# A change to a kernel

A Trainium2 kernel in Tile. Each change is traced through the code before it is run; then its result is given, and at the end why.

## The inputs

The reference program's inputs, by name, type and shape:

~~~text
x: float32 [4, 64, 256, 256]
L0_conv_z: float32 [1, 256, 33]
L0_conv_Xw1: float32 [33, 64]
L0_conv_Xb1: float32 [64]
L0_conv_Xw2: float32 [64, 64]
L0_conv_Xb2: float32 [64]
L0_conv_Xw3: float32 [64, 64]
L0_conv_Xb3: float32 [64]
L0_conv_Xwo: float32 [64, 64]
L0_conv_Xfreq: float32 [1, 64]
L0_conv_Yw1: float32 [33, 64]
L0_conv_Yb1: float32 [64]
L0_conv_Yw2: float32 [64, 64]
L0_conv_Yb2: float32 [64]
L0_conv_Yw3: float32 [64, 64]
L0_conv_Yb3: float32 [64]
L0_conv_Ywo: float32 [64, 64]
L0_conv_Yfreq: float32 [1, 64]
L0_conv_bias: float32 [64]
~~~

## The kernel

This version passes the check below.

~~~python
import math
from contextlib import ExitStack
import concourse.bass as bass
import concourse.tile as tile
from concourse import mybir
from concourse.masks import make_identity
from concourse._compat import with_exitstack
F32 = mybir.dt.float32
I32 = mybir.dt.int32
AF = mybir.ActivationFunctionType
ALU = mybir.AluOpType
AX = mybir.AxisListType
AFTER = mybir.DependencyInfo(mybir.DependencyClass.Sync, mybir.DependencyReason.DATA)
NB, C, L = 4, 64, 256
P, H2 = 128, 2
EMB, ORDER = 33, 64
PIX = L * L
CG = 8
HP = P // 2
STEP = 9
NJ = 29
NSAMP = (NB * PIX + STEP - 1) // STEP
EPS = 0.01
N_ITER = 5
GW = P + L
FP = 4096
TP1 = 6.28125
TP2 = 2.0 * math.pi - TP1
MAGIC = 12582912.0
@with_exitstack
def conv_whiten_kernel(ctx: ExitStack, tc: tile.TileContext, a: dict, out: bass.AP):
    nc = tc.nc
    x = a["x"]
    const = ctx.enter_context(tc.tile_pool(name="const", bufs=1))
    xpool = ctx.enter_context(tc.tile_pool(name="xpool", bufs=4))
    epool = ctx.enter_context(tc.tile_pool(name="epool", bufs=2))
    spool = ctx.enter_context(tc.tile_pool(name="spool", bufs=NB))
    tpool = ctx.enter_context(tc.tile_pool(name="tpool", bufs=3))
    o1pool = ctx.enter_context(tc.tile_pool(name="o1pool", bufs=4))
    dram = ctx.enter_context(tc.tile_pool(name="dram", bufs=1, space=bass.MemoryType.DRAM))
    psA = ctx.enter_context(tc.tile_pool(name="psA", bufs=8, space=bass.MemoryType.PSUM))
    y_d = [dram.tile([H2 * C, PIX // H2], F32, tag=f"y{n}", name=f"y_d{n}") for n in range(NB)]
    g_d = dram.tile([P, GW], F32, tag="g", name="g_d")
    g0_d = dram.tile([2, GW], F32, tag="g0", name="g0_d")
    scratch = epool.tile([P, 16, L], F32, tag="extra", name="scratch")
    zw = scratch[0:EMB, 13:15, :].rearrange("p a w -> p (a w)")[:, 0 : L + P]
    nc.sync.dma_start(out=zw, in_=a["zw"])
    cols = const.tile([P, 4], F32, tag="cols", name="cols")
    nc.scalar.dma_start(out=cols, in_=a["cols"])
    bf = const.tile([P, 3], F32, tag="bf", name="bf")
    nc.vector.memset(bf[:, 0:1], 0.0)
    nc.scalar.activation(bf[:, 1:2], bf[:, 0:1], AF.Sin)
    wbd = scratch[:, 0:2, :].rearrange("p a w -> p (a w)")[:, 0 : 3 * P]
    nc.sync.dma_start(out=wbd, in_=a["wbd"])
    decay = scratch[:, 15, :]
    mask = const.tile([P, NB, H2, STEP], I32, tag="mask", name="mask")
    bias = const.tile([P, C], F32, tag="bias", name="bias")
    def load_x(t, g, n, c):
        nc.sync.dma_start(
            out=t[:, c : c + 2],
            in_=x[n, g][:, c : c + 2],
        )
    steps = [(g, n) for g in range(C // CG - 2) for n in range(NB)]
    steps += [(g, n) for n in range(NB) for g in range(C // CG - 2, C // CG)]
    x_tiles = [xpool.tile([P, CG, H2, L], F32, tag="in", name=f"x{u}") for u in range(4)]
    for c in range(0, CG, 2):
        load_x(x_tiles[0], *steps[0], c)
        if c == 0:
            nc.sync.dma_start(out=decay, in_=a["decay"])
    nc.sync.dma_start(out=mask, in_=a["mask"])
    nc.sync.dma_start(out=bias, in_=a["bias"].partition_broadcast(P))
    ident = const.tile([P, P], F32, tag="ident", name="ident")
    make_identity(nc, ident)
    samp = []
    for n in range(NB):
        t = spool.tile([P, FP], F32, tag="samp", name=f"samp{n}")
        samp.append(
            t[:, 0 : H2 * NJ * (C + 1)].rearrange("p (b j c) -> p b j c", b=H2, j=NJ)
        )
        nc.gpsimd.memset(samp[n][:, :, :, C : C + 1], 1.0)
        nc.gpsimd.memset(samp[n][:, :, NJ - 1, 0:C], 0.0)
    rows = const.tile([P, STEP], F32, tag="rows", name="rows")
    nc.gpsimd.tensor_copy(rows, mask[:, NB - 1, 0, :])
    pick = const.tile([P, STEP, P], F32, tag="pick", name="pick")
    for s in range(STEP):
        nc.gpsimd.tensor_scalar(pick[:, s, :], ident, rows[:, s : s + 1], None, ALU.mult)
    taps = scratch[:, 11:13, :].rearrange("p a w -> p (a w)")[:, 0:GW]
    nc.gpsimd.memset(taps[:, L:GW], 0.0)
    freq = cols[:, 3:4]
    nc.vector.tensor_scalar(bf, cols[:, 0:3], freq, None, ALU.mult)
    idle = o1pool.tile([P, H2 * L], F32, tag="o1", name="idle")
    nc.vector.memset(idle, 0.0)
    def busy(times):
        p = psA.tile([P, P], F32, tag="psA", name="busy")
        for _ in range(times):
            nc.tensor.matmul(p, lhsT=idle[:, 0:P], rhs=idle[:, P : 2 * P], start=True, stop=True)
    hs, wt = [zw[:, u * P : (u + 1) * P] for u in range(2)], zw[:, L : L + P]
    for i in range(3):
        for u in range(2):
            pm = psA.tile([P, P], F32, tag="psA", name=f"pm{i}_{u}")
            nc.tensor.matmul(pm, lhsT=wt, rhs=hs[u], start=True, stop=True)
            half = slice(u * P, (u + 1) * P)
            arg, k, nxt = (scratch[:, 2 + 3 * i + v, half] for v in range(3))
            nc.scalar.activation(arg, pm, AF.Identity, bias=bf[:, i : i + 1], scale=freq)
            nc.vector.tensor_scalar(k, arg, 1.0 / (2.0 * math.pi), MAGIC, ALU.mult, ALU.add)
            nc.vector.tensor_scalar(k, k, MAGIC, None, ALU.subtract)
            for part in (TP1, TP2):
                nc.vector.scalar_tensor_tensor(arg, k, -part, arg, ALU.mult, ALU.add)
            nc.vector.tensor_scalar(arg, arg, 3.1415925, -3.1415925, ALU.min, ALU.max)
            nc.scalar.activation(nxt, arg, AF.Sin)
            hs[u] = nxt
        wt = wbd[:, i * P : (i + 1) * P]
        busy((5, 10, 9)[i])
    for u in range(2):
        half = slice(u * P, (u + 1) * P)
        pf = psA.tile([P, P], F32, tag="psA", name=f"pf{u}")
        nc.tensor.matmul(pf, lhsT=wt, rhs=hs[u], start=True, stop=True)
        nc.vector.tensor_tensor(taps[:, half], pf, decay[:, half], ALU.mult)
    nc.sync.dma_start(out=g0_d, in_=taps[0:2])
    nc.scalar.dma_start(out=g_d, in_=taps)
    busy(20)
    def new_toeplitz(g):
        return tpool.tile([P, 2, CG, L], F32, tag="toep", name=f"toep_{g}")
    def load_toeplitz(t, g, f, half, lo=0, hi=CG):
        source, row = (g0_d, 0) if (g, f, lo) == (0, 0, 0) else (g_d, f * C + g * CG + lo)
        skip = 0 if f == half else HP
        nc.sync.dma_start(
            out=t[half * HP : (half + 1) * HP, f, lo:hi, skip:],
            in_=bass.AP(
                tensor=source.tensor,
                offset=source.offset + row * GW + skip,
                ap=[[1, HP], [GW, hi - lo], [1, L - skip]],
            ),
        )
    def toeplitz_products(units, ks):
        fence = {}
        for k in ks:
            w = HP if k == L // HP - 1 else P
            for u, unit in enumerate(units):
                ends = []
                for m in range(H2):
                    for q in range(0, P, w):
                        for low in range(2):
                            ps, src, t = unit[(k + low) % 2]
                            parts = slice(low * HP, (low + 1) * HP)
                            stop = HP * k - 1 if k else None
                            mm = nc.tensor.matmul(
                                ps[q : q + w, m, HP * k : L],
                                lhsT=src[parts, k // 2, m * P + q : m * P + q + w],
                                rhs=t[parts, : stop : -1] if k else t[parts, ::-1],
                                start=(k == ks[0] and m == 0),
                                stop=(k == ks[-1] and m == H2 - 1),
                                skip_group_check=True,
                            )
                            if m == 0 and k != ks[0]:
                                tc.add_manual_dep(
                                    mm.ins, fence[u].ins.name, AFTER, reason="row tiles"
                                )
                            if m == H2 - 1:
                                ends.append(mm.ins.name)
                if k != ks[-1]:
                    fence[u] = nc.gpsimd.nop()
                    for name in ends:
                        tc.add_manual_dep(fence[u].ins, name, AFTER, reason="row tiles")
    def toeplitz_alone(jobs, which):
        fence = {}
        for step in range(L // HP):
            for m in range(H2):
                for u, (ps, src, t) in enumerate(jobs):
                    k = step ^ u
                    low = (k + which) % 2
                    parts = slice(low * HP, (low + 1) * HP)
                    stop = HP * k - 1 if k else None
                    mm = nc.tensor.matmul(
                        ps[m][:, HP * k : L],
                        lhsT=src[parts, k // 2, m * P : (m + 1) * P],
                        rhs=t[parts, : stop : -1] if k else t[parts, ::-1],
                        start=(step == 0),
                        stop=(step == L // HP - 1),
                        skip_group_check=True,
                    )
                    if step:
                        tc.add_manual_dep(mm.ins, fence[m, u].ins.name, AFTER, reason="row tiles")
                    if step < L // HP - 1:
                        fence[m, u] = nc.gpsimd.nop()
                        tc.add_manual_dep(fence[m, u].ins, mm.ins.name, AFTER, reason="row tiles")
    def half_group(item, which):
        g, n, c, xt, o1s = item
        jobs = []
        for u in range(2):
            banks = [
                psA.tile([P, L], F32, tag="psA", name=f"ph{which}_{g}_{n}_{c + u}_{m}")
                for m in range(H2)
            ]
            jobs.append((banks, (o1s[u] if which else xt[:, c + u]), toep[g][:, which, c + u, :]))
        toeplitz_alone(jobs, which)
        if which == 0:
            for u in range(2):
                o1s.append(o1pool.tile([P, H2, L], F32, tag="o1", name=f"o1_{g}_{n}_{c + u}"))
        for m in range(H2):
            for u in range(2):
                ps = jobs[u][0][m]
                if which == 0:
                    copy = nc.vector.tensor_copy if u else nc.scalar.copy
                    for to, fr in ((slice(0, HP), slice(HP, P)), (slice(HP, P), slice(0, HP))):
                        copy(o1s[u][to, m], ps[fr])
                else:
                    ch = g * CG + c + u
                    nc.vector.scalar_tensor_tensor(
                        xt[:, c + u, m], xt[:, c + u, m], bias[:, ch : ch + 1], ps,
                        ALU.mult, ALU.add,
                    )
    def pack_by_pe(g, n, yt, cs):
        pk = psA.tile([P, H2, cs.stop - cs.start, NJ], F32, tag="psA", name=f"pk_{cs.start}")
        for s in range(STEP):
            for b in range(H2):
                nj = (L - s + STEP - 1) // STEP
                nc.tensor.matmul(
                    pk[:, b, :, 0:nj],
                    lhsT=pick[:, (s - b) % STEP, :],
                    rhs=yt[:, cs, b, s : s + STEP * (nj - 1) + 1 : STEP],
                    start=(s == 0 and b == 0),
                    stop=(s == STEP - 1 and b == H2 - 1),
                    skip_group_check=True,
                )
        dst = samp[n][:, :, :, g * CG + cs.start : g * CG + cs.stop]
        nc.scalar.copy(dst[:, 0], pk[:, 0].rearrange("p c j -> p j c"))
        copy = nc.vector.tensor_copy if cs.stop == CG else nc.scalar.copy
        copy(dst[:, 1], pk[:, 1].rearrange("p c j -> p j c"))
    def pack_ops(g, n, yt, cs):
        def op(s):
            nj = (L - s + STEP - 1) // STEP
            src = yt[:, cs, :, s : s + STEP * (nj - 1) + 1 : STEP].rearrange("p c b j -> p b j c")
            dst = samp[n][:, :, 0:nj, g * CG + cs.start : g * CG + cs.stop]
            m = mask[:, n, :, s : s + 1].unsqueeze(3).to_broadcast([P, H2, nj, cs.stop - cs.start])
            nc.vector.copy_predicated(dst, m, src)
        cost = 0.3 + 1.5e-3 * H2 * NJ * (cs.stop - cs.start)
        return [(cost, lambda s=s: op(s)) for s in range(STEP)]
    cov = const.tile([P, C + 1], F32, tag="cov", name="cov")
    nc.gpsimd.memset(cov, 0.0)
    def covariance(n):
        pc = psA.tile([P, C + 1], F32, tag="psA", name=f"pc{n}")
        for b in range(H2):
            for j in range(NJ):
                half = slice(C * (j % 2), C * (j % 2 + 1))
                nc.tensor.matmul(
                    pc[half],
                    lhsT=samp[n][:, b, j, 0:C],
                    rhs=samp[n][:, b, j, :],
                    start=(b == 0 and j < 2),
                    stop=(b == H2 - 1 and j >= NJ - 2),
                    skip_group_check=True,
                )
        nc.vector.scalar_tensor_tensor(cov, pc, 1.0 / NSAMP, cov, ALU.mult, ALU.add)
    pieces = [(n, q) for n in range(NB) for q in range(PIX // H2 // FP)]
    homes = [
        {"t": (tpool, "toep"), "s": (spool, "samp"), "i": (xpool, "in"), "e": (epool, "extra")}[k]
        for k in "eetssiistiits"
    ]
    def load_y(i):
        n, q = pieces[i]
        pool, tag = homes[i % len(homes)]
        t = pool.tile([P, FP], F32, tag=tag, name=f"yi_{n}_{q}")
        nc.sync.dma_start(out=t, in_=y_d[n][:, q * FP : (q + 1) * FP])
        return t
    def load_next():
        loaded[len(loaded)] = load_y(len(loaded))
    loaded = {}
    todo = []
    pending = []
    def bank(name):
        return psA.tile([P, H2, L], F32, tag="psA", name=name)
    blocks = {}
    for g in range(1, C // CG):
        first = 16 * g - 14 if g < C // CG - 1 else 16 * g - 22
        for part in range(8):
            k = first + (part * 12 // 8 if g < C // CG - 2 else part)
            blocks[k // 4, k % 4 * 2] = (g, part)
    early = {
        (26, 4): 1, (27, 0): 1, (27, 4): 1, (28, 0): 1, (29, 6): 1, (30, 2): 1, (31, 2): 1, (31, 4): 1, (31, 6): 1
    }
    orders = [list(range(L // HP)), list(reversed(range(L // HP)))]
    def pack(time=math.inf):
        while todo and time > 0:
            cost, op = todo.pop(0)
            op()
            time -= cost
    def group(first, second):
        units = []
        g1, n1, c1, x1, o1s1 = first
        g2, n2, c2, x2, o1s2 = second
        for u in range(2):
            job2 = (bank(f"p2_{g2}_{n2}_{c2 + u}"), o1s2[u], toep[g2][:, 1, c2 + u, :])
            job1 = (bank(f"p1_{g1}_{n1}_{c1 + u}"), x1[:, c1 + u], toep[g1][:, 0, c1 + u, :])
            units.append((job1, job2))
        toeplitz_products(units, orders[0])
        orders.reverse()
        for u in range(2):
            o1 = o1pool.tile([P, H2, L], F32, tag="o1", name=f"o1_{g1}_{n1}_{c1 + u}")
            for to, fr in ((slice(0, HP), slice(HP, P)), (slice(HP, P), slice(0, HP))):
                nc.scalar.copy(o1[to], units[u][0][0][fr])
            o1s1.append(o1)
            ch = g2 * CG + c2 + u
            nc.vector.scalar_tensor_tensor(
                x2[:, c2 + u], x2[:, c2 + u], bias[:, ch : ch + 1], units[u][1][0],
                ALU.mult, ALU.add,
            )
        pack(2.5)
        store(second)
    def store(second):
        g, n, c, yt, _ = second
        last = (g, n) == steps[-1]
        for b in range(H2):
            row = b * C + g * CG + c
            nc.sync.dma_start(
                out=y_d[n][row : row + 2, :].rearrange("c (p w) -> p c w", w=L),
                in_=yt[:, c : c + 2, b],
            )
        if last and c == CG // 2 - 2 or not last and c == CG - 2:
            todo.extend(pack_ops(g, n, yt, slice(0, c + 2)))
    spins = []
    def spin(times):
        p = psA.tile([P, P], F32, tag="psA", name=f"spin{len(spins)}")
        spins.append(p)
        for _ in range(times):
            nc.tensor.matmul(p, lhsT=ident, rhs=ident, start=True, stop=True)
    room = []
    def place(width, rows=P):
        if not room or room[-1][1] + width > H2 * L:
            t = o1pool.tile([P, H2 * L], F32, tag="o1", name=f"chain{len(room)}")
            room.append([t, 0])
        t, at = room[-1]
        room[-1][1] += width
        return t[0:rows, at : at + width]
    def product(lhsT, rhs, name):
        p = psA.tile([lhsT.shape[1], rhs.shape[1]], F32, tag="psA", name=name)
        nc.tensor.matmul(p, lhsT=lhsT, rhs=rhs, start=True, stop=True)
        return p
    def whitening(i15, ones):
        one_i15 = i15[:, 0]
        pd = product(fold, cov, "pd")
        A = place(C, rows=C)
        nc.vector.scalar_tensor_tensor(A, ident[0:C, 0:C], EPS, pd[:, 0:C], ALU.mult, ALU.add)
        mean = place(1, rows=C)
        nc.scalar.copy(mean, pd[:, C : C + 1])
        sq = place(C, rows=C)
        nc.vector.tensor_tensor(sq, A, A, ALU.mult)
        pa2 = product(A, A, "pa2")
        pn = product(ones, sq, "pn")
        A1b, A2a, A2b = (place(C, rows=C) for _ in range(3))
        nc.scalar.activation(A1b, A, AF.Copy, scale=-1.125)
        nc.scalar.activation(A2a, pa2, AF.Copy, scale=-0.125)
        nc.scalar.activation(A2b, pa2, AF.Copy, scale=0.75)
        ssq, hm, s0, r, r3, h, rn = (place(1) for _ in range(7))
        nc.vector.tensor_reduce(ssq, pn, AX.X, ALU.add)
        nc.scalar.activation(s0, ssq, AF.Sqrt)
        nc.vector.tensor_scalar(hm, ssq, -0.5, None, ALU.mult)
        Ah = place(C, rows=C)
        nc.vector.tensor_scalar(Ah, A, -0.5, None, ALU.mult)
        pa3 = product(A2a, A, "pa3")
        spin(7)
        nc.vector.reciprocal(r, s0)
        nc.vector.tensor_scalar(r3, r, r, r, ALU.mult, ALU.mult)
        nc.vector.tensor_scalar(h, r, 1.5, None, ALU.mult)
        nc.vector.scalar_tensor_tensor(rn, r3, hm, h, ALU.mult, ALU.add)
        s1 = place(1)
        nc.scalar.activation(s1, rn, AF.Sqrt)
        rn_c = rn[0:C]
        U, V = (place(C, rows=C) for _ in range(2))
        Ts, Ms, Zs, Qs = ([place(w, rows=C) for _ in range(2)] for w in (C, C, C + 1, C))
        nc.vector.scalar_tensor_tensor(U, pa3, rn_c, A2b, ALU.mult, ALU.add)
        nc.vector.scalar_tensor_tensor(V, U, rn_c, A1b, ALU.mult, ALU.add)
        T, M, Z = Ts[0], Ms[0], Zs[0]
        nc.vector.scalar_tensor_tensor(T, V, rn_c, one_i15, ALU.mult, ALU.add)
        nc.vector.tensor_scalar(M, V, rn_c, -2.0, ALU.mult, ALU.mult)
        r1, s2, rs, nrs = (place(1) for _ in range(4))
        steps_rs = [
            lambda: nc.vector.reciprocal(r1, s1),
            lambda: nc.vector.scalar_tensor_tensor(s2, rn, r1, s1, ALU.mult, ALU.add),
            lambda: nc.vector.tensor_scalar(rs, s2, 0.5, None, ALU.mult),
            lambda: nc.vector.tensor_scalar(nrs, s2, -0.5, None, ALU.mult),
        ]
        def next_z(k, T):
            pz = product(T, Zs[(k - 1) % 2], f"pz{k}")
            nc.scalar.copy(Zs[k % 2], pz)
        before = None
        for k in range(1, N_ITER - 1):
            pq = product(T, T, f"pq{k}")
            if before is not None:
                next_z(k - 1, before)
            spin(1)
            Q = Qs[k % 2]
            nc.vector.tensor_copy(Q, pq)
            pm = product(Q, M, f"pm_{k}")
            before = T
            if k == 1:
                nc.vector.scalar_tensor_tensor(Z[:, 0:C], Ah, rn_c, one_i15, ALU.mult, ALU.add)
                pzm = product(Z[:, 0:C], mean, "pzm")
                nc.scalar.copy(Z[:, C : C + 1], pzm)
            if k < N_ITER - 2:
                spin(1)
                T, M = Ts[k % 2], Ms[k % 2]
                nc.vector.scalar_tensor_tensor(T, pm, -0.5, one_i15, ALU.mult, ALU.add)
                nc.vector.tensor_copy(M, pm)
                for _ in range(2):
                    steps_rs.pop(0)()
            else:
                next_z(k, T)
                spin(1)
                T = place(2 * C, rows=C)
                nc.vector.scalar_tensor_tensor(
                    T.rearrange("p (u c) -> p u c", u=2),
                    pm.unsqueeze(1).to_broadcast([C, 2, C]), -0.5, i15, ALU.mult, ALU.add,
                )
        Z = Zs[(N_ITER - 2) % 2]
        pw = product(T, Z, "pw")
        W = place(C)
        nc.vector.tensor_scalar(W, pw[:, 0:C], rs, None, ALU.mult)
        shift = const.tile([P, 1], F32, tag="shift", name="shift")
        nc.scalar.activation(shift, pw[:, C : C + 1], AF.Copy, scale=nrs)
        return W, shift
    engines = mybir.EngineType
    with tc.manual_schedule(
        engines={engines.PE, engines.SP, engines.DVE, engines.Activation, engines.Pool}
    ):
        toep = {0: new_toeplitz(0)}
        for f, lo, hi in ((0, 0, 2), (0, 2, 4), (0, 4, 6), (1, 0, 2), (0, 6, 8), (1, 2, 4), (1, 4, 8)):
            for half in range(2):
                load_toeplitz(toep[0], 0, f, half, lo, hi)
        for c in range(0, CG, 2):
            load_x(x_tiles[1], *steps[1], c)
        for i, (g, n) in enumerate(steps):
            xt = x_tiles[i % 4]
            for c in range(0, CG, 2):
                item = (g, n, c, xt, [])
                if g == C // CG - 1 and n > 0 and c == 4:
                    covariance(n - 1)
                if len(pending) == 2:
                    group(item, pending.pop(0))
                else:
                    half_group(item, 0)
                pending.append(item)
                if i == 0 and c == 6:
                    fold = const.tile([P, C], F32, tag="fold", name="fold")
                    nc.vector.tensor_tensor(fold, ident[:, 0:C], ident[:, C:P], ALU.add)
                    nc.scalar.activation(bf[:, 0:1], samp[0][:, 0, 0, C : C + 1], AF.Sqrt)
                if i + 2 < len(steps):
                    load_x(x_tiles[(i + 2) % 4], *steps[i + 2], c)
                if (i, c) in blocks:
                    tg, part = blocks[i, c]
                    if part == 0:
                        toep[tg] = new_toeplitz(tg)
                    lo = part % 2 * CG // 2
                    load_toeplitz(toep[tg], tg, part // 4, part // 2 % 2, lo, lo + CG // 2)
                for _ in range(early.get((i, c), 0)):
                    load_next()
        g, n, c, yt, _ = pending[0]
        for item in pending:
            half_group(item, 1)
            pack(1.0)
            store(item)
        pack()
        i15 = place(2 * C, rows=C).rearrange("p (u c) -> p u c", u=2)
        for u in range(2):
            nc.vector.tensor_scalar(i15[:, u], ident[0:C, 0:C], 1.5, None, ALU.mult)
        ones = place(P, rows=C)
        nc.gpsimd.memset(ones, 1.0)
        for lo in range(CG // 2, CG, 2):
            pack_by_pe(g, n, yt, slice(lo, lo + 2))
        covariance(NB - 1)
        while len(loaded) < len(homes):
            load_next()
        W, shift = whitening(i15, ones)
    halves = [slice(u * C, (u + 1) * C) for u in range(2)]
    for i, (n, q) in enumerate(pieces):
        yt = loaded.pop(i)
        o = out[n].rearrange("b c f -> (b c) f")[:, q * FP : (q + 1) * FP]
        part = FP if 1 < i < len(pieces) - 2 else FP // 4
        for w in range(FP // 1024):
            po = [
                psA.tile([P, 512], F32, tag="psA", name=f"po_{n}_{q}_{w}_{u}") for u in range(2)
            ]
            cols = [slice((2 * w + k) * 512, (2 * w + k + 1) * 512) for k in range(2)]
            for k in range(2):
                for u in range(2):
                    nc.tensor.matmul(
                        po[u][halves[k]], lhsT=W[halves[u]], rhs=yt[halves[u], cols[k]],
                        start=True, stop=True,
                    )
            for k in range(2):
                nc.scalar.activation(
                    yt[halves[0], cols[k]], po[0][halves[k]], AF.Identity, bias=shift[halves[k]]
                )
                nc.vector.tensor_scalar(
                    yt[halves[1], cols[k]], po[1][halves[k]], shift[halves[k]], None, ALU.add
                )
            end = (w + 1) * 1024
            if end % part == 0:
                nc.gpsimd.dma_start(out=o[:, end - part : end], in_=yt[:, end - part : end])
        if i + len(homes) < len(pieces):
            loaded[i + len(homes)] = load_y(i + len(homes))
def _constants():
    import numpy as np
    t = np.linspace(0.0, 1.0, L).astype(np.float32)
    lo, hi = math.log(0.01) / 1.5, math.log(0.01) / 0.3
    deltas = np.linspace(lo, hi, C).astype(np.float32)
    d = np.exp(-(t[None, :] * np.abs(deltas)[:, None]).astype(np.float64))
    decay = np.concatenate([d / (2 * L), d])[:, ::-1].astype(np.float32)
    p, n, b, s = np.ogrid[0:P, 0:NB, 0:H2, 0:STEP]
    mask = ((n * PIX + (b * P + p) * L + s) % STEP == 0).astype(np.int32)
    return {"decay": decay, "mask": mask}
def _laid_out(inputs):
    import numpy as np
    def of(name):
        return [np.asarray(inputs[f"L0_conv_{f}{name}"]) for f in "XY"]
    zw = np.concatenate([np.asarray(inputs["L0_conv_z"])[0, ::-1].T] + of("w1"), axis=1)
    cols = np.stack([np.concatenate(of(k), axis=-1).reshape(P) for k in ("b1", "b2", "b3", "freq")], 1)
    wbd = np.zeros((P, 3, P), np.float32)
    for i, k in enumerate(("w2", "w3", "wo")):
        for f, w in enumerate(of(k)):
            wbd[f * ORDER : (f + 1) * ORDER, i, f * ORDER : (f + 1) * ORDER] = w
    return {"zw": zw, "cols": cols, "wbd": wbd.reshape(P, 3 * P)}
def kernel(**inputs):
    import numpy as np
    import concourse.bacc as bacc
    from concourse.bass_utils import run_bass_kernel_spmd
    x = np.asarray(inputs["x"]).reshape(NB, C // CG, CG, H2, P, L).transpose(0, 1, 4, 2, 3, 5)
    given = {"x": x, "bias": inputs["L0_conv_bias"], **_laid_out(inputs)}
    given.update(_constants())
    nc = bacc.Bacc("TRN2", target_bir_lowering=False, num_devices=1, dynamic_dma_scratch_size=1024)
    arrays, aps = {}, {}
    for k, v in given.items():
        v = np.ascontiguousarray(v)
        arrays[f"in_{k}_dram"] = v
        aps[k] = nc.dram_tensor(
            f"in_{k}_dram", v.shape, mybir.dt.from_np(v.dtype), kind="ExternalInput"
        ).ap()
    out = nc.dram_tensor("out_0_dram", (NB, H2, C, PIX // H2), F32, kind="ExternalOutput").ap()
    with tile.TileContext(nc) as tc:
        conv_whiten_kernel(tc, aps, out)
    r = run_bass_kernel_spmd(nc, [arrays], core_ids=[0])
    y = np.asarray(r.results[0]["out_0_dram"]).reshape(NB, H2, C, PIX // H2)
    return np.ascontiguousarray(y.transpose(0, 2, 1, 3)).reshape(NB, C, L, L)
~~~

## The check

Each version is built for the chip and then run in the instruction-level simulator with its race detector on. The run must end, and the outputs must be finite and agree with the reference within bounds. A version can fail by a data race, a semaphore race, a deadlock, NaN or inf, wrong values, a read of memory that it has not written, or a refusal by the build. The simulator fills memory that was never written with NaN and refuses most reads of bytes that still belong to an earlier tile. Tile gives a tile its slot at its first write; tiles of one tag take their slots in the order in which the code first writes them, while other ready work may be reordered; a deadlock over slots is found when the kernel is built.

## Change 1, to the kernel above

~~~diff
--- before.py
+++ after.py
@@ -255,7 +255,7 @@
     pieces = [(n, q) for n in range(NB) for q in range(PIX // H2 // FP)]
     homes = [
         {"t": (tpool, "toep"), "s": (spool, "samp"), "i": (xpool, "in"), "e": (epool, "extra")}[k]
-        for k in "eetssiistiits"
+        for k in "eetssiistitis"
     ]
     def load_y(i):
         n, q = pieces[i]
@@ -277,14 +277,18 @@
             k = first + (part * 12 // 8 if g < C // CG - 2 else part)
             blocks[k // 4, k % 4 * 2] = (g, part)
     early = {
-        (26, 4): 1, (27, 0): 1, (27, 4): 1, (28, 0): 1, (29, 6): 1, (30, 2): 1, (31, 2): 1, (31, 4): 1, (31, 6): 1
+        (26, 4): 1, (27, 0): 1, (27, 4): 1, (28, 0): 1, (29, 0): 1, (29, 6): 1, (30, 6): 1, (31, 0): 1, (31, 2): 1, (31, 6): 1
     }
     orders = [list(range(L // HP)), list(reversed(range(L // HP)))]
+    credit = [0.0]
     def pack(time=math.inf):
-        while todo and time > 0:
+        credit[0] += time
+        while todo and credit[0] > 0:
             cost, op = todo.pop(0)
             op()
-            time -= cost
+            credit[0] -= cost
+        if not todo:
+            credit[0] = min(credit[0], 0.0)
     def group(first, second):
         units = []
         g1, n1, c1, x1, o1s1 = first
@@ -305,19 +309,21 @@
                 x2[:, c2 + u], x2[:, c2 + u], bias[:, ch : ch + 1], units[u][1][0],
                 ALU.mult, ALU.add,
             )
-        pack(2.5)
         store(second)
+        pack(2.92)
     def store(second):
         g, n, c, yt, _ = second
-        last = (g, n) == steps[-1]
+        halves = g >= C // CG - 2
         for b in range(H2):
             row = b * C + g * CG + c
             nc.sync.dma_start(
                 out=y_d[n][row : row + 2, :].rearrange("c (p w) -> p c w", w=L),
                 in_=yt[:, c : c + 2, b],
             )
-        if last and c == CG // 2 - 2 or not last and c == CG - 2:
-            todo.extend(pack_ops(g, n, yt, slice(0, c + 2)))
+        if c == CG - 2 and (g, n) != steps[-1]:
+            todo.extend(pack_ops(g, n, yt, slice(CG // 2 if halves else 0, CG)))
+        elif c == CG // 2 - 2 and halves:
+            todo.extend(pack_ops(g, n, yt, slice(0, CG // 2)))
     spins = []
     def spin(times):
         p = psA.tile([P, P], F32, tag="psA", name=f"spin{len(spins)}")
@@ -433,7 +439,7 @@
             xt = x_tiles[i % 4]
             for c in range(0, CG, 2):
                 item = (g, n, c, xt, [])
-                if g == C // CG - 1 and n > 0 and c == 4:
+                if g == C // CG - 1 and n > 0 and c == 0:
                     covariance(n - 1)
                 if len(pending) == 2:
                     group(item, pending.pop(0))
@@ -462,11 +468,12 @@
         pack()
         i15 = place(2 * C, rows=C).rearrange("p (u c) -> p u c", u=2)
         for u in range(2):
-            nc.vector.tensor_scalar(i15[:, u], ident[0:C, 0:C], 1.5, None, ALU.mult)
+            nc.gpsimd.tensor_scalar(i15[:, u], ident[0:C, 0:C], 1.5, None, ALU.mult)
         ones = place(P, rows=C)
         nc.gpsimd.memset(ones, 1.0)
         for lo in range(CG // 2, CG, 2):
             pack_by_pe(g, n, yt, slice(lo, lo + 2))
+        spin(4)
         covariance(NB - 1)
         while len(loaded) < len(homes):
             load_next()
~~~

### Trace

1. The diff, hunk by hunk.
- `homes` becomes `"eetssiistitis"`: entries 10 and 11 swap, so 10 is `t` (toep) and 11 is `i` (in).
- `early` goes from 9 loads to 10, at different points. All are SP DMAs into the extra, toep, samp and in tags.
- `pack` carries `credit` across calls. It decides when `copy_predicated` into `samp` is issued.
- In `group`, `store` now comes before `pack(2.92)`.
- In `store`, steps with g >= 6 queue their packing as two halves of 4 channels.
- `covariance(n - 1)` moves from c == 4 to c == 0. It takes one psA bank and reads `samp[n-1]`.
- `i15` is now written by gpsimd. `spin(4)` adds one psA tile before `covariance(3)`.

2. Numbering. Let k = 4i + c/2. Steps 24..31 are (6,0),(7,0),(6,1),(7,1),(6,2),(7,2),(6,3),(7,3). Two items are pending, so the group at k stores item k-2. A full-step op costs 0.3 + 0.0015·58·8 = 0.996. A half-step op costs 0.648, so nine cost 5.832, against 5.84 for two calls.

3. Is every pack into `samp[n-1]` issued before the earlier covariance? If not, finite wrong values follow. Steps below 24: nine ops are queued, and calls run 3, 3, 3, leaving credits -0.068, -0.136, -0.204. The fourth call finds `todo` empty and clamps credit to 0. Step 23 is queued at k=97:
- k=97: 3 ops. k=98: 3 ops.
- k=99: step 24's first half joins; 2.784 runs the last 3 full ops, credit -0.204, 9 left.
- k=100: 2.716 runs 5, credit -0.524, 4 left.
- k=101: 9 join; 2.396 runs 4, credit -0.196, 9 left.
- k=102: 2.724 runs 5, 4 left.
- k=103: 9 join, 2.404 runs 4, 9 left. k=104: 5 run, 4 left.
- k=105: item 103 = (step 25, c=6) queues the last half for `samp[0]`; 2.412 runs the 4 older ops, 9 left.
- k=106: 2.74 runs 5. k=107: 2.42 runs 4, which are exactly the last ones for `samp[0]`.

`covariance(0)` is issued at k=108, ahead of the group. No packing is outstanding for it.

4. The later trips drift by +0.008 per pair. The odd calls need credit above 1.944 and the even ones above 2.592; both values only rise. Item 111 is queued at k=113 and finished at k=115, with `covariance(1)` at k=116. Item 119 is queued at 121 and finished at 123, with `covariance(2)` at 124. The margin is one call with nothing to spare, but this is Python arithmetic and is fixed.

5. Can a `load_x` overwrite a chunk before its late pack reads it? `x_tiles[(i + 2) % 4]` is the tile of step i-2. The second half of step j finishes packing at (j+1, c=6), and the overwrite starts at (j+2, c=0). Step 23 finishes at k=99 and its tile is reloaded from k=100. Tile orders the DMA behind the earlier reads.

6. Channel coverage. For g >= 6, c==2 queues `slice(0, 4)` and c==6 queues `slice(4, 8)`. For g < 6, c==6 queues 0..8. The last step queues only 0..4, since the first test fails at c==6 and the `elif` needs c==2. `pack_by_pe` covers 4..6 and 6..8. Each channel is packed once. With `store` first, channels c and c+1 have already received their `scalar_tensor_tensor` result, so no half reads unfinished x. The local `halves` in `store` does not touch the later list of that name.

7. `pack()` with infinity: credit becomes inf, stays inf through the subtractions, and `min(credit[0], 0.0)` resets it to 0. No NaN forms, since nothing subtracts inf.

8. Slots of the early loads. The ten are 0:e k=106, 1:e 108, 2:t 110, 3:s 112, 4:s 116, 5:i 119, 6:i 123, 7:s 124, 8:t 125, 9:i 127.
- s: loads 3, 4 and 7 need `samp[0]`, `samp[1]`, `samp[2]`. Their last readers, the covariances, were issued at k=108, 116 and 124, each ahead of the load.
- t: load 2 takes toep 5's slot (last use k=97). Load 8 needs toep 6; its last item is 123, used as `second` in the group at k=125, which precedes `load_next`.
- i: load 5 needs step 28's tile, packed by k=119. Load 6 needs step 29's, packed by 123. Load 9 needs step 30's, packed by 127. All precede the load.

Could an SP wait close a cycle? The last `load_x` is at k=119, before load 5 in the same trip, and the last toeplitz block is at k=97. At k=116, load 4 waits only for PE work whose packs were issued at k<=115, whose inputs came from earlier SP DMAs. No cycle forms.

9. After the loop, load 10 (t) takes toep 7, load 11 (i) takes step 31's tile after `pack_by_pe`, and load 12 (s) takes `samp[3]` after `covariance(3)`. The home counts are e 2, t 3, s 4, i 4, matching the bufs, so piece i+13 reuses piece i's tag in cyclic order.

10. DRAM contents. Pieces 0..7 belong to n=0, whose last store is at k=105, before load 0 at 106. Pieces 8 and 9 belong to n=1, stored by k=113, before 125. Pieces 10..12 are n=1 too.

11. PSUM. `pc` is first written before the c==0 group's four banks. It needs one of eight banks, and the previous group's copies were already issued, so it gets one. Its matmuls contract all 128 partitions and alternate column halves, each with its own start on its own quadrants, as the Trainium skill (PSUM — Partial Sum Buffer) describes zero regions. The fences of `toeplitz_products` stay per unit, one for its two banks, and no matmul of any other tile enters them. `spin(4)` writes a fresh bank with start and stop each time and is read by nobody; `spins` and `ident` exist by then.

12. Is `i15` legal on gpsimd? Input `ident` and output `chain0` are both SBUF, partitions 0..63, fp32, with an immediate scalar. The Trainium skill (GPSIMD Engine Reference) bars PSUM operands and warns of a Pool read of another core's partitions; here each core reads partitions it owns, and `ident` was finished long before. The DVE readers get a Tile wait. The chain tile's o1 slot comes from o1 tiles consumed by matmuls already issued, and every Pool nop those need precedes it in the queue. The value 1.5·I is unchanged.

13. Weighing. The riskiest access is `covariance(0)` reading `samp[0]` at k=108, with the last four packs issued at k=107; `pack(2.92)` placed after `store(second)` closes it. The slot loads at k=119, 123 and 127 rest on the same count and hold. No fault was found, so the forecast is that the version passes.

Verdict before the run: it passes the check (chance of passing: 91 in 100).

### Result

The version passed the check. It also gave the right result on a Trainium2 chip.

## Why change 1 passed

A near version read memory that it had not written, or went out of bounds:

~~~text
RuntimeError: Attempt to read data for sbuf tensor samp0_110 (id: 16) accessed memory that's partially uninitialized
~~~

From that version to this one:

~~~diff
--- before.py
+++ after.py
@@ -310,6 +310,6 @@
                 ALU.mult, ALU.add,
             )
+        store(second)
         pack(2.92)
-        store(second)
     def store(second):
         g, n, c, yt, _ = second
~~~

Decided by code arithmetic: every `copy_predicated` that fills `samp[n - 1]` must be issued before `covariance(n - 1)` reads it. The change moves that read to `c == 0`, which is k = 108 for n = 1 (k = 4i + c/2). The last half-step of `samp[0]` (step 25, c = 6) is stored at k = 105.

With `store(second)` ahead of `pack(2.92)`, its nine ops join four older ones before that call. A half-step op costs 0.648. The calls at k = 105, 106 and 107 start from credits 2.412, 2.74 and 2.42 and run 4, 5 and 4 ops. The thirteenth op is the last for `samp[0]`, so no call is to spare.

The near version packs first, so each batch waits for the next call. Replayed, k = 105 starts from 2.732 and runs 5 ops, and only then is the last half queued: 13 ops are left. The calls at k = 106 and 107 run 4 and 5, leaving four ops (s = 5 to 8) behind `covariance(0)`. The message fits: `samp0_110` is "partially uninitialized". It names the tile, not the reader; `covariance(0)` is the likely one.

The old kernel also packed before storing. There the nine ops queued at k = 105 ran three per call by k = 108, and `c == 4` put the covariance at k = 110.

The trace in hindsight. The forecast was right. Step 3 decided it: its replay from k = 97 to k = 107 recounts correctly, down to the last four ops for `samp[0]` at k = 107. Step 4 repeats the count for `covariance(1)` and `covariance(2)`, and step 13 names the statement order that the near version reverses. One sentence of step 3 is false: a late pack would not leave "finite wrong values". Only column `C` and row `NJ - 1` of `samp` are memset, so the covariance reads memory never written, and the near version's run was refused for that. The clean run settles the doubts about slot order of the early loads, the bank for `pc`, and `i15` on gpsimd for the simulator; the separate chip run gave the right result. How the near version behaves on a chip is not run.

To carry over. When a reader moves earlier and the writes that feed it are issued from a budgeted queue, replay the queue call by call with its carried credit, and note whether a batch is queued before or after that trip's drain call.
